# A change to a kernel

A Trainium2 kernel in raw Bass for eight cores. Each change is traced through the code before it is run; then its result is given, and at the end why.

## The inputs

From the reference program:

~~~python
kernel_name = 'mk_vit_tower_cls_d2_tok_img768_r4_a4e19a'
~~~

The reference program's inputs, by name, type and shape, before any split over the cores:

~~~text
x: float32 [16, 3, 128, 128]
cls_tok: float32 [1, 1, 192]
L0_tok_ln1_g: float32 [768]
L0_tok_ln1_b: float32 [768]
L0_tok_W: float32 [768, 192]
L0_tok_b: float32 [192]
L0_tok_ln2_g: float32 [192]
L0_tok_ln2_b: float32 [192]
L0_attn_Wq: float32 [192, 192]
L0_attn_Wk: float32 [192, 192]
L0_attn_Wv: float32 [192, 192]
L0_attn_Wo: float32 [192, 192]
L0_ffn_attn_q: float32 [4, 192, 768]
L0_ffn_attn_k: float32 [4, 192, 768]
L0_ffn_attn_v: float32 [4, 192, 768]
L0_ffn_attn_o: float32 [4, 768, 192]
L0_ffn_ffn_wi: float32 [4, 192, 768]
L0_ffn_ffn_wo: float32 [4, 768, 192]
L0_ffn_ln1: float32 [4, 192]
L0_ffn_ln2: float32 [4, 192]
L0_ffn_ln_f: float32 [192]
L0_ffn_rel_emb: float32 [32, 12]
L0_ffn_gate_w: float32 [2, 192, 8]
L0_ffn_moe_w1: float32 [2, 8, 192, 768]
L0_ffn_moe_w2: float32 [2, 8, 768, 192]
L1_attn_sc_token: float32 [1, 196, 192]
L1_attn_W_qkv: float32 [192, 576]
L1_attn_W_proj: float32 [192, 192]
L1_attn_b_proj: float32 [192]
L1_ffn_w_fc_sh: float32 [192, 192]
L1_ffn_w_proj_sh: float32 [192, 192]
L1_ffn_w1: float32 [8, 192, 192]
L1_ffn_w2: float32 [8, 192, 192]
L1_ffn_router_w: float32 [8, 192]
L1_ffn_balance_bias: float32 [8]
~~~

## The kernel

This version passes the check below. Parts that the changes do not touch are left out, as marked.

~~~python
import numpy as np
import concourse.bass as bass
from concourse import mybir
from contextlib import ExitStack
F32 = mybir.dt.float32
U32 = mybir.dt.uint32
ALU = mybir.AluOpType
ACT = mybir.ActivationFunctionType
AX = mybir.AxisListType
CORES = 8
ALL_IMAGES, SIDE, PATCH, COLORS = 16, 8, 16, 3
IMAGES = ALL_IMAGES // CORES
NP = SIDE * SIDE
N = NP + 1
T = IMAGES * N
# ... lines 16 to 18 left out
HEADS, DH, DK = 12, 16, 64
HP = 32
HG = 128 // HP
NG = HEADS // HG
F, FC = 768, 6
FH = FC // 2
HB = HEADS // 2
# ... lines 26 to 32 left out
NBUCKETS, MAX_DISTANCE = 32, 128
BK = 128 // NBUCKETS
BGROUPS = -(-N // BK)
# ... lines 36 to 47 left out
ENTRIES = [("tok", W), ("a_qv", 3 * D * 2), ("a_k", 2 * HP * HEADS), ("a_o", 2 * D)]
# ... lines 49 to 53 left out
ENTRIES += [("b_sc", 2 * SC + 2 * D), ("b_k", 2 * HP * HEADS), ("b_q", 2 * HP * HEADS), ("b_o", NG * D),
# ... lines 55 to 72 left out
def bucket_one_hot():
# ... lines 74 to 76 left out
    scale = np.float32(np.log(MAX_DISTANCE / exact))
    large = exact + (np.log(np.maximum(n, 1).astype(np.float32) / np.float32(exact)) / scale
# ... lines 79 to 81 left out
    return np.concatenate([np.pad(hot, ((0, 0), (b, 0)))[:, :2 * N - 1] for b in range(BK)], 0)
# ... lines 83 to 94 left out
class Count:
    def __init__(self, sem, per, start=0):
        self.sem, self.per, self.start = sem, per, start
    def at(self, step, n):
        return self.start + step * self.per + n
def wait(eng, c, step, n):
    if c.at(step, n) > 0:
        eng.wait_ge(c.sem, c.at(step, n))
def vit_tower(nc, a, out):
    ctx = ExitStack()
    with ctx:
# ... lines 106 to 109 left out
        def count(name, per=1, start=0):
            return Count(sem(name), per, start)
# ... lines 112 to 116 left out
        bw = sb("bw", [BK * NBUCKETS, 2 * N - 1 + BK * HEADS])
# ... lines 118 to 124 left out
        ug = sb("ug", [128, 2, T])
# ... lines 126 to 128 left out
        rstd = sb("rstd", [128, T])
        half_y = sb("half_y", [128, T])
        y_scaled = sb("y_scaled", [128, 2, T])
        rcol = sb("rcol", [N, IMAGES])
        bias = sb("bias", [N, HEADS, N])
        qT = sb("qT", [128, FC, T])
        kz = sb("kz", [128, FC, IMAGES, 2 * N])
        v = sb("v", [128, IMAGES, F])
        big = sb("big", [128, 9408])
        mx = sb("mx", [N, IMAGES, HEADS])
        sm = sb("sm", [N, IMAGES, HEADS])
# ... lines 140 to 158 left out
        def part(p, *shape):
# ... lines 160 to 166 left out
        P = part(N, 2, IMAGES, HB * N)
        PT = part(128, 2, IMAGES, HB * N)
        cT = part(128, FC, T)
        cR = part(128, 4, FH * N)
        hid = part(128, 4, FC, T)
        cwb = part(128, E, T)
        cut[0] = 0
        X = part(128, PIX)
        Xn = part(128, PIX)
        Xt = part(128, PJ, 128)
        yn = part(128, D0 + 2 * D1)
        cut[0] = 0
        aP = part(N, IMAGES, NG, HG * N)
        aR = part(128, IMAGES, NG * N)
        ayT = part(128, NG, T)
        q3 = part(128, NG * T)
        cut[0] = 0
        bP = part(N, IMAGES, HEADS, KT * SCH)
        bPT = part(SCH, 2, KT, 2 * N)
        kcat = part(128, NG, IMAGES, KEYS)
        cut[0] = 0
        r2 = part(128, E // 2 + 1, 3, T)
        rc = part(128, E // 2, 3, T)
        qz = kz.rearrange("p (g x) i n -> p g (x i n)", g=NG)[:, :, 0:IMAGES * HG * N].rearrange("p g (i n) -> p g i n", i=IMAGES)
        kT = kz.rearrange("p f i n -> p (f i n)")[:, 0:FC * T].rearrange("p (f t) -> p f t", f=FC)
        k3 = qT[:, 0:NG, :]
        yT = qT[:, NG:2 * NG, :]
        bR = qT[:, 0:NG, :]
        pick = ug_next[:, 0, 0:128]
        vz = v[:, :, 0:HEADS * HP].rearrange("p i (h d) -> p i h d", h=HEADS)
        vp = vz[0:N]
        vsp = v[0:SCH, :, HEADS * HP:2 * HEADS * HP].rearrange("p j (h d) -> p j h d", h=HEADS)
        bank = ctx.enter_context(nc.psum_tensor("bank", [128, 8, 512], F32))
# ... lines 200 to 214 left out
        t_var, t_rs = count("t_var"), count("t_rs")
# ... lines 216 to 224 left out
        l_mean = count("l_mean")
        l_xc = count("l_xc", 2)
        l_sq = count("l_sq", 2)
        l_var = count("l_var")
        l_rs = count("l_rs")
        l_done = count("l_done")
# ... lines 231 to 240 left out
        y_half, y_copy, y_0, y_1 = (count(f"y_{x}") for x in ("half", "copy", "0", "1"))
        n_u = count("n_u", 4)
        n_ug = count("n_ug", 4)
        n_sq = count("n_sq", 4, -2)
        n_ms = count("n_ms", 3, -1)
        n_rs = count("n_rs", 2)
        n_rc = count("n_rc")
        n_next = count("n_next", 4)
# ... lines 249 to 256 stand in the diff
        pt_full, pt_ev = count("pt_full", 4), count("pt_ev", 4)
        c_full, c_inv, c_ev = count("c_full", 4), count("c_inv", 4), count("c_ev", 4)
        f_up = count("f_up", 2)
        f_ev0, f_ev1 = count("f_ev0"), count("f_ev1")
        f_dn = count("f_dn")
        g_log, g_sub, g_exp, g_cw, g_cwt, g_cws = (count(f"g_{x}") for x in ("log", "sub", "exp", "cw", "cwt", "cws"))
        g_bc, g_bev = count("g_bc", 3), count("g_bev", 3)
        e_up, e_act = count("e_up", 2 * E), count("e_act", 2 * E)
        e_muld, e_mulp = count("e_muld", E), count("e_mulp", E)
        e_dn = count("e_dn", E - 1)
# ... lines 267 to 283 left out
        r_bc, r_mul = sem("r_bc"), sem("r_mul")
        r_rs, r_shared = sem("r_rs"), sem("r_shared")
        r_res = sem("r_res")
        v_step, a_step = sem("v_step"), sem("a_step")
        def over(x, n):
            return x.unsqueeze(1).broadcast_to([x.shape[0], n, x.shape[1]])
        def chunks(x, n):
            return x[:, 0:n * T].rearrange("p (j t) -> p j t", j=n)
# ... lines 292 to 298 stand in the diff
        SPREAD_BANKS = (6, 7, 2, 3)
        HIDDEN = [((p, k), (p + 1, k), (p + k, 2)) for p in range(0, E // 2, 2) for k in range(2)]
        GROUPS = [(i, g) for i in range(IMAGES) for g in range(NG)]
        def last_use(k):
            name = LOADS[k]
            if name == "tok":
                return t_y, 1
            if name == "a_qv":
# ... lines 307 to 309 left out
            if name == "a_o":
                return y_1.sem, y_1.at(OUTS["a"], 1)
            if name[0] == "o":
                y = y_1 if name[1] == "c" else y_0
                return y.sem, y.at(OUTS["o" + name[-1]], 1)
            if name[:2] == "wc":
                return y_1.sem, y_1.at(OUTS[f"f{name[-1]}"], 1)
            if name[:2] == "wf":
                layer = int(name[2])
                if layer in MOE_LAYERS:
                    return f_dn.sem, f_dn.at(MOE_LAYERS.index(layer), 1)
                return y_0.sem, y_0.at(OUTS[f"f{layer}"], 1)
            if name[0] == "w" and name[2] == "_":
                m, e = MOE_LAYERS.index(int(name[3])), int(name[5])
                if name[1] == "1":
                    return e_up.sem, e_up.at(m, 2 * e + 2)
                if e == E - 1 and m == 0:
                    return y_half.sem, y_half.at(HALVED[f"f{name[3]}"], 1)
                if e == E - 1:
                    return y_0.sem, y_0.at(OUTS[f"f{name[3]}"], 1)
                return e_dn.sem, e_dn.at(m, e + 1)
            c = {"q": q_full, "k": k_full, "v": v_full, "wi": f_up}[name[:-1]]
            return c.sem, c.at(int(name[-1]), c.per)
# ... lines 333 to 336 left out
        def heads_of(u):
            i, g, k = PAIRS[u]
            return [(g * HG + x, slice(x * HP, (x + 1) * HP)) for x in (k, k + 2)]
# ... lines 340 to 345 left out
        def _(sp):
# ... lines 347 to 354 left out
            def sources(name, slot):
# ... lines 356 to 360 left out
                if name == "a_o":
                    first = w[:, 0:D].rearrange("(g r) c -> r g c", g=2)
                    parts = []
                    for x in range(HG):
                        r, dst = slice(x * DH, (x + 1) * DH), slot[x * HP:x * HP + DH, 0:NG * 2 * D0]
# ... lines 366 to 395 left out
            for k, name in enumerate(LOADS):
# ... lines 397 to 400 left out
                if k == 0:
                    sp.dma_start(bw[:, :], a["buckets"]).then_inc(s_bw, 16)
# ... lines 403 to 415 left out
        def loaded(eng, name):
            k = LOAD[name]
            eng.wait_ge(s_w[k % RING], ARRIVED[name])
            return ring[:, k % RING, :]
        @block.gpsimd
        def _(pool):
# ... lines 422 to 441 left out
            pool.tensor_scalar(router, router, -1.0, None, ALU.mult).then_inc(c_cls, 1)
            pool.wait_ge(c_cls, 5)
            def times_gain(gain, layer):
                for c in range(2):
                    pool.tensor_scalar(ug_next[:, c, :], uT[:, c, :], vecs(gain, 2 * layer + c), None,
                                       ALU.mult).then_inc(n_next.sem, 1)
            for layer in range(LAYERS):
# ... lines 449 to 457 left out
                def by_head(u, x, op):
                    h, i = UNITS[u]
                    p = P[:, h, i, :].rearrange("p (h k) -> p h k", h=HB)
                    return pool.tensor_tensor(p, p, x[:, i, h * HB:(h + 1) * HB].unsqueeze(2).broadcast_to([N, HB, N]), op)
# ... lines 462 to 470 left out
                if layer in MOE_LAYERS:
                    m = MOE_LAYERS.index(layer)
                    for e in range(E):
                        wait(pool, g_bev, m, e // 3 + 1)
                        wait(pool, e_act, m, 2 * e + 2)
                        x = hid[:, slot(e), FH:FC, :]
                        pool.tensor_tensor(x, x, over(cwb[:, e, :], FH), ALU.mult).then_inc(e_mulp.sem, 1)
# ... lines 478 to 481 left out
            pool.memset(v[:, :, 0:2 * HEADS * HP].rearrange("p i (h d) -> p i h d", d=HP)[:, :, :, DH:DH + 1], 1.0).then_inc(c_mem, 1)
# ... lines 483 to 485 left out
            for k in range(2):
# ... lines 487 to 490 left out
                pool.tensor_tensor(y, y, bR[:, g0:g1, i * N:(i + 1) * N], ALU.mult).then_inc(b_nrm, 1)
            pool.wait_ge(r_sqr, 1)
            pool.wait_ge(r_rs, 1)
            pool.tensor_tensor(r2[:, 0, 0:2, :], r2[:, 0, 0:2, :], over(rstd[:, :], 2), ALU.mult).then_inc(r_shared, 1)
        @block.scalar
        def _(act):
            act.dma_start(X[:, 0:PIX // 2], a["patches"][:, 0:PIX // 2]).then_inc(s_x[0], 16)
            steps = [0]
            def power_of(dst, src, power, bias, scale, signal):
                steps[0] += 1
                act.activation(dst, src, ACT.Ln, bias=bias, scale=scale).then_inc(a_step, 1)
                act.wait_ge(a_step, steps[0])
                act.activation(dst, dst, ACT.Exp, scale=power).then_inc(signal, 1)
            def inverse_root(dst, src, eps, signal, scale=1.0):
                power_of(dst, src, -0.5, eps[:, :], scale, signal.sem)
# ... lines 506 to 513 left out
            for j in range(3):
                act.activation(Xt[:, j, :], bank[:, 0, j * 128:(j + 1) * 128], ACT.Identity,
                               scale=vecs("ln1_g", j), bias=vecs("ln1_b", j)).then_inc(t_xa, 1)
# ... lines 517 to 519 left out
            act.activation(hT[:, 0, :].rearrange("p (i n) -> p i n", n=N)[:, :, 1:N],
                           bank[:, 3, 0:128].rearrange("p (i n) -> p i n", n=NP), ACT.Identity,
                           scale=vecs("ln2_g"), bias=vecs("ln2_b")).then_inc(t_ha, 1)
            for s in range(2):
                act.wait_ge(t_bias, s + 1)
                k0, k1 = BSPLIT[s] * BK, min(N, BSPLIT[s + 1] * BK)
                act.activation(bias[:, :, k0:k1], bank[0:N, s, 0:(k1 - k0) * HEADS].rearrange("p (k h) -> p h k", h=HEADS),
                               ACT.Copy).then_inc(t_bev, 1)
            def column_root(layer, eps, scale=1.0):
                wait(act, n_ms, layer, 2)
                inverse_root(rcol[:, :], bank[0:N, 5, 0:IMAGES], eps[0:N], n_rc, scale=scale)
            def ln_block(k):
# ... lines 532 to 535 left out
                if k == 1:
                    inverse_root(rstd[:, :], bank[:, 7, 0:T], eps56, n_rs, scale=1.0 + EPS6)
                    column_root(0, eps56, scale=1.0 + EPS6)
                inverse_root(ln_rstd[:, :], bank[:, 7, 0:T], eps5, l_rs)
            def own_blocks(heads, src, signal):
                for h in heads:
                    r = slice(h * HP, (h + 1) * HP)
                    act.activation(qz[r, :, :, h * N:(h + 1) * N],
                                   src[r, 0:NG * T].rearrange("p (g i n) -> p g i n", g=NG, i=IMAGES),
                                   ACT.Copy).then_inc(signal, 1)
            ln_block(0)
            act.wait_ge(c_mem, 1)
            for i in range(IMAGES):
                act.wait_ge(a_s, i + 1)
                act.activation(aP[:, i].rearrange("p g (x q) -> p x g q", x=HG),
                               bank[0:N, A_SCORES[i]:A_SCORES[i] + HG, 0:NG * N].rearrange("p x (g q) -> p x g q", g=NG), ACT.Square,
                               scale=DH ** -0.5, bias=ones[0:N, 0:1]).then_inc(a_sqr, 1)
# ... lines 553 to 563 left out
            def t5_root(layer, which):
                wait(act, n_ms, layer, 1 + 2 * which)
                inverse_root(rstd[:, :], bank[:, 6 if which else 7, 0:T], eps6, n_rs)
                if not which and layer < LAYERS:
                    column_root(layer, eps6)
            def exp(layer, u):
                h, i = UNITS[u]
                wait(act, p_sub, layer, u + 1)
                act.activation(P[:, h, i, :], P[:, h, i, :], ACT.Exp).then_inc(p_exp.sem, 1)
            for layer in range(LAYERS):
                if layer:
                    t5_norm(layer, 0)
                else:
# ... lines 577 to 598 stand in the diff
                    t5_squares(layer, 1)
                    wait(act, f_up, layer, 1)
                    act.activation(hid[:, 0, 0:FH, :], chunks(bank[:, 4], FH), ACT.Relu).then_inc(f_ev0.sem, 1)
                    t5_root(layer, 1)
                else:
                    t5_norm(layer, 1)
                    m = MOE_LAYERS.index(layer)
                    wait(act, g_sub, m, 1)
                    act.activation(gw[:, :, 1:2], gw[:, :, 0:1], ACT.Exp).then_inc(g_exp.sem, 1)
                    ready(ACT.Gelu)
                    def spread_weights(k):
                        n = min(3, E - 3 * k)
                        wait(act, g_bc, m, k + 1)
                        act.activation(cwb[:, 3 * k:3 * k + n, :], chunks(bank[:, 6 + k % 2], n), ACT.Copy).then_inc(g_bev.sem, 1)
                    for e in range(E):
                        for s in range(2):
# ... lines 615 to 619 left out
                            act.activation(hid[:, slot(e), s * FH:(s + 1) * FH, :],
                                           chunks(bank[:, (0, 4)[e % 2] + s], FH), ACT.Gelu).then_inc(e_act.sem, 1)
# ... lines 622 to 626 left out
            for g in range(NG):
                act.wait_ge(b_sc, 1)
                for i in range(IMAGES):
                    act.activation(kcat[:, g, i, 0:SC], bank[:, g, 0:SC], ACT.Copy).then_inc(b_sca, 1)
# ... lines 631 to 634 left out
            act.activation(rq[:, :], bank[0:N, 3, 0:IMAGES], ACT.Copy, scale=DH ** -0.5).then_inc(b_rq, 1)
            act.wait_ge(b_rq, 1)
            def exps(u):
                i, s = u // HB, 2 * (u % HB)
                act.wait_ge(b_mx, u + 1)
                for k in range(2):
                    last = act.activation(bP[:, i, s + k, 0:KEYS], bank[0:N, 2 * (u % AHEAD) + k, 0:KEYS], ACT.Exp,
                                          scale=rq[:, i:i + 1] if undivided(u) else 1.0, bias=mx[:, i, s + k:s + k + 1])
# ... lines 643 to 648 left out
            for u in range(0, BU, 2):
# ... lines 650 to 653 left out
                act.activation(bPT[:, 0].rearrange("p t n -> p (t n)"), bank[0:SCH, transposed_bank(u), 0:KT * 2 * N],
                               ACT.Copy).then_inc(b_pa, 1)
# ... lines 656 to 663 left out
            power_of(rcol[:, :], bank[0:N, 5, 2 * IMAGES * E:2 * IMAGES * E + IMAGES], -0.5, eps5[0:N], 1.0, r_col)
            act.wait_ge(r_col, 1)
            for i in range(IMAGES):
                act.activation(lg[:, i, :], bank[0:N, 5, i * E:(i + 1) * E], ACT.Exp, scale=rcol[:, i:i + 1]).then_inc(r_exp, 1)
            wait(act, l_var, 3, 1)
            power_of(rstd[:, :], bank[:, 7, 0:T], -1.0, eps5[:, :], 1.0, r_rs)
            for p in range(E // 2 + 1):
                act.wait_ge(r_up, p + 1)
                n = 3 if p else 2
                act.activation(r2[:, p, 0:n, :], chunks(bank[:, p], n), ACT.Relu).then_inc(r_rel, 1)
# ... lines 674 to 676 left out
        def _(dve):
            steps = [0]
            def step(ins):
# ... lines 680 to 684 left out
            halves_of_x = [slice(h * PIX // 2, (h + 1) * PIX // 2) for h in range(2)]
# ... lines 686 to 688 left out
            step(last)
            dve.bn_aggr(out=mv[:, :], in_=st[:, :, :].rearrange("p s c -> p (s c)")).then_inc(t_var.sem, 1)
            wait(dve, t_rs, 0, 1)
            for h in range(2):
                dve.tensor_scalar(Xn[:, halves_of_x[h]], X[:, halves_of_x[h]], mv[:, 0:1], rs[:, :],
                                  ALU.subtract, ALU.mult).then_inc(t_xn, 1)
            dve.wait_ge(s_vec, NVECS)
            dve.wait_ge(t_tr, 2)
            for j in range(3, PJ):
                dve.tensor_scalar(Xt[:, j, :], bank[:, 1, (j - 3) * 128:(j - 2) * 128], vecs("ln1_g", j), vecs("ln1_b", j),
                                  ALU.mult, ALU.add).then_inc(t_xd, 1)
            dve.wait_ge(t_y, 1)
            yt = bank[:, 2, 0:D]
            step(dve.bn_stats(out=st[:, 0, :], in_=yt))
            dve.bn_aggr(out=mv[:, :], in_=st[:, 0, :]).then_inc(t_var.sem, 1)
            wait(dve, t_rs, 1, 1)
            for c0, c1, n in ((0, 0, D), (D, D0, D1)):
                dve.tensor_scalar(yn[:, c0:c0 + n], yt[:, c1:c1 + n], mv[:, 0:1], rs[:, :],
                                  ALU.subtract, ALU.mult).then_inc(t_yn, 1)
            dve.wait_ge(t_yt, 1)
            dve.tensor_scalar(hT[:, 1, :].rearrange("p (i n) -> p i n", n=N)[:, :, 1:N],
                              bank[:, 4, 0:128].rearrange("p (i n) -> p i n", n=NP), vecs("ln2_g", 1), vecs("ln2_b", 1),
                              ALU.mult, ALU.add).then_inc(t_hd, 1)
            def divided(layer):
                wait(dve, n_rs, layer, 2)
                wait(dve, n_ug, layer, 4)
                for c in range(2):
                    dve.tensor_tensor(xn[:, c, :], ug[:, c, :], rstd[:, :], ALU.mult).then_inc(g_xn.sem, 1)
            def ln_block(k, meanwhile=None):
# ... lines 718 to 722 left out
                if k == 1:
                    wait(dve, l_xc, k, 2)
                    for c in range(2):
                        dve.tensor_scalar(ug[:, c, :], xc[:, c, :], vecs("t5_ln1", c), None, ALU.mult).then_inc(n_ug.sem, 1)
                wait(dve, l_rs, k, 1)
                dve.tensor_tensor(uT[:, :, :], xc[:, :, :], over(ln_rstd[:, :], 2), ALU.mult).then_inc(l_done.sem, 1)
# ... lines 729 to 735 left out
            dve.tensor_tensor(k3, chunks(bank[:, 1], NG), over(ln_rstd[:, :], NG), ALU.mult).then_inc(a_kd, 1)
            dve.wait_ge(a_q, 1)
            dve.tensor_tensor(q3.rearrange("p (g t) -> p g t", g=NG), chunks(bank[:, 0], NG), over(ln_rstd[:, :], NG),
                              ALU.mult).then_inc(a_qr, 1)
            dve.wait_ge(a_v, 1)
            dve.wait_ge(c_mem, 3)
            dve.tensor_copy(vp[:, :, :, 0:DH], bank[0:N, 2, 0:IMAGES * D].rearrange("p (i h d) -> p i h d", i=IMAGES, h=HEADS)
                            ).then_inc(a_vd, 1)
            for i in range(IMAGES):
                dve.wait_ge(a_sqr, i + 1)
                p = aP[:, i].rearrange("p g (x q) -> p (g x) q", x=HG)
                dve.scalar_tensor_tensor(p, p, 1.0, over(causal, HEADS), ALU.add, ALU.mult).then_inc(a_p, 1)
            for i in range(IMAGES):
                dve.wait_ge(a_y, i + 1)
                dve.wait_ge(a_r, i + 1)
                dve.tensor_tensor(ayT[:, :, i * N:(i + 1) * N], bank[:, A_Y[i], 0:NG * N].rearrange("p (g q) -> p g q", g=NG),
                                  aR[:, i, :].rearrange("p (g q) -> p g q", g=NG), ALU.mult).then_inc(a_yd, 1)
# ... lines 753 to 757 left out
            def residual(layer, which, c, src):
                n = 2 * which + c + 1
                if which and layer not in MOE_LAYERS:
                    wait(dve, n_rs, layer, 2)
                    step(dve.tensor_tensor(y_scaled[:, c, :], src, rstd[:, :], ALU.mult))
# ... lines 763 to 767 left out
                    wait(dve, n_next, layer, n)
                if c:
                    add()
                if more:
                    gain = vecs("t5_ln1", 2 * (layer + 1) + c) if which else vecs("t5_ln2", 2 * layer + c)
                    dve.scalar_tensor_tensor(ug[:, c, :], src, gain, ug_next[:, c, :], ALU.mult, ALU.add).then_inc(n_ug.sem, 1)
                if not c:
                    add()
# ... lines 776 to 783 stand in the diff
                wait(dve, p_add, layer, u + 1)
                dve.tensor_reduce(mx[:, i, h * HB:(h + 1) * HB], P[:, h, i, :].rearrange("p (h k) -> p h k", h=HB), AX.X, ALU.max,
                                  negate=True).then_inc(p_max.sem, 1)
            def best_two(src, found=None):
                for i in range(IMAGES):
                    last = dve.max(top[:, i, :], src[:, i, :])
                step(last)
                if found:
# ... lines 792 to 794 left out
                step(last)
                step(dve.tensor_copy(idf[:, :, :], idx[:, :, :]))
            def one_hot(i, place, then, op, dst):
                if place:
                    return dve.tensor_scalar(dst[:, i, :], iot[:, i, :], idf[:, i, 1:2], then, ALU.is_equal, op)
                return dve.scalar_tensor_tensor(dst[:, i, :], iot[:, i, :], idf[:, i, 0:1], then, ALU.is_equal, op)
            dve.wait_ge(t_bev, 2)
            for layer in range(LAYERS):
                wait(dve, n_rs, layer, 1)
                if layer == 0:
# ... lines 805 to 811 stand in the diff
                    h, i = UNITS[u]
                    wait(dve, pt_full, layer, u + 1)
                    dve.tensor_copy(PT[0:N, h, i, :], bank[0:N, u, 0:HB * N]).then_inc(pt_ev.sem, 1)
                def contexts(u):
                    h, i = UNITS[u]
                    wait(dve, c_inv, layer, u + 1)
# ... lines 818 to 836 stand in the diff
                    residual(layer, 0, c, bank[:, c, 0:T])
                moe = layer in MOE_LAYERS
                if moe:
                    m = MOE_LAYERS.index(layer)
                    divided(layer)
                    wait(dve, n_rs, layer, 2)
                    for s, f_ev in enumerate((f_ev0, f_ev1)):
                        wait(dve, f_up, layer, s + 1)
                        dve.scalar_tensor_tensor(hid[:, DENSE, s * FH:(s + 1) * FH, :], chunks(bank[:, 4 + s], FH), 0.0,
                                                 over(rstd[:, :], FH), ALU.max, ALU.mult).then_inc(f_ev.sem, 1)
                else:
                    wait(dve, f_up, layer, 2)
                    dve.tensor_scalar(hid[:, 0, FH:FC, :], chunks(bank[:, 5], FH), 0.0, None, ALU.max).then_inc(f_ev1.sem, 1)
                if moe:
# ... lines 851 to 857 left out
                    for i in range(IMAGES):
                        last = one_hot(i, 1, gw[:, i, 1:2], ALU.mult, m2)
                    step(last)
# ... lines 861 to 863 left out
                    step(last)
                    dve.tensor_tensor(cw, m1[:, :, :], gw[:, :, 2:3].broadcast_to([N, IMAGES, E]), ALU.mult).then_inc(g_cw.sem, 1)
                    wait(dve, g_cwt, m, 1)
                    dve.tensor_copy(cwT[0:E, :], bank[0:E, 6, 256:256 + T]).then_inc(g_cws.sem, 1)
                    for e in range(E):
                        wait(dve, g_bev, m, e // 3 + 1)
                        wait(dve, e_act, m, 2 * e + 1)
                        x = hid[:, slot(e), 0:FH, :]
                        dve.tensor_tensor(x, x, over(cwb[:, e, :], FH), ALU.mult).then_inc(e_muld.sem, 1)
# ... lines 873 to 880 left out
            step(dve.tensor_tensor(xn[:, :, :], uT[:, :, :], over(rstd[:, :], 2), ALU.mult))
            for c in range(2):
                dve.scalar_tensor_tensor(hT[:, c, :], xn[:, c, :], vecs("ln_f", c), hT[:, c, :], ALU.mult, ALU.add).then_inc(f_res, 1)
            dve.wait_ge(c_mem, 7)
            dve.wait_ge(f_res, 2)
            def shared_values():
                dve.wait_ge(b_sc, 2)
                dve.tensor_copy(vsp[:, :, :, 0:DH], bank[0:SCH, 5, 0:2 * D].rearrange("p (j h d) -> p j h d", j=2, h=HEADS)
# ... lines 889 to 894 left out
            dve.tensor_tensor(kcat[:, :, :, SC:KEYS], bank[:, 4, 0:NG * T].rearrange("p (g i n) -> p g i n", g=NG, i=IMAGES),
                              by_token(slice(0, 128)), ALU.mult).then_inc(b_kd, 1)
            dve.wait_ge(b_qkv, 2)
            for h in (1, 3):
                r = slice(h * HP, (h + 1) * HP)
                dve.scalar_tensor_tensor(qz[r, :, :, h * N:(h + 1) * N],
                                         bank[r, 6, 0:NG * T].rearrange("p (g i n) -> p g i n", g=NG, i=IMAGES), DH ** -0.5,
                                         by_token(slice(h * HP, (h + 1) * HP)), ALU.mult, ALU.mult).then_inc(b_qd, 1)
            def largest(u):
                i, s = u // HB, 2 * (u % HB)
                dve.wait_ge(b_s, u + 1)
                b0 = 2 * (u % AHEAD)
                m = mx[:, i, s:s + 2]
                last = dve.tensor_reduce(m, bank[0:N, b0:b0 + 2, 0:KEYS], AX.X, ALU.max, negate=True)
                if undivided(u):
                    step(last)
                    dve.wait_ge(b_rq, 1)
                    last = dve.tensor_scalar(m, m, rq[:, i:i + 1], None, ALU.mult)
                last.then_inc(b_mx, 1)
            def raw(k):
                dve.wait_ge(b_y, (HB, 2 * HB - 2)[k])
                dve.tensor_copy(*context(*NORMED[k])).then_inc(b_raw, 1)
            for u in range(AHEAD):
                largest(u)
            dve.wait_ge(b_qkv, 4)
            dve.tensor_copy(vp[:, :, :, 0:DH], bank[0:N, 7, 0:IMAGES * D].rearrange("p (i h d) -> p i h d", i=IMAGES, h=HEADS)
                            ).then_inc(b_vd, 1)
            for u in range(BU):
                if u + AHEAD < BU and not u % 2:
                    largest(u + AHEAD)
                if u % 2:
# ... lines 926 to 929 left out
                    if u + AHEAD < BU:
                        largest(u + AHEAD)
                if u == HB:
# ... lines 933 to 937 left out
            dve.tensor_tensor(y, x, bR[:, g0:g1, i * N:(i + 1) * N], ALU.mult).then_inc(b_end, 1)
# ... lines 939 to 947 left out
            step(dve.tensor_scalar(lg[:, :, :], lg[:, :, :], 1.0, None, ALU.add))
            step(dve.reciprocal(lg[:, :, :], lg[:, :, :]))
            step(dve.tensor_tensor(cw, lg[:, :, :], over(vecs("balance", 0, E)[0:N], IMAGES), ALU.add))
            best_two(cw)
            for place, m in enumerate((m1, m2)):
                for i in range(IMAGES):
                    last = dve.scalar_tensor_tensor(m[:, i, :], iot[:, i, :], idf[:, i, place:place + 1], lg[:, i, :],
                                                    ALU.is_equal, ALU.mult)
            step(last)
            step(dve.tensor_tensor(m1[:, :, :], m1[:, :, :], m2[:, :, :], ALU.add))
            step(dve.reduce_sum(gw[:, :, 0], m1[:, :, :], AX.X))
            step(dve.tensor_scalar(gw[:, :, 0:1], gw[:, :, 0:1], 1e-20, None, ALU.add))
            step(dve.reciprocal(gw[:, :, 1:2], gw[:, :, 0:1]))
            dve.tensor_tensor(cw_by_tile, m1[:, :, :].unsqueeze(2).broadcast_to([N, IMAGES, HG, E]),
                              gw[:, :, 1:2].unsqueeze(2).broadcast_to([N, IMAGES, HG, E]), ALU.mult).then_inc(r_cw, 1)
            dve.wait_ge(r_rs, 1)
            dve.wait_ge(r_cwt, 1)
            dve.tensor_tensor(cwT[:, :], bank[:, 5, 256:256 + T], rstd[:, :], ALU.mult).then_inc(r_cws, 1)
            for p in range(E // 2):
                dve.wait_ge(r_sqr, p + 2)
                dve.wait_ge(r_bc, p + 1)
                spread = chunks(bank[:, SPREAD_BANKS[p]], 3)
                for a, b in ((0, 1), (1, 3)) if p == 0 else ((0, 3),):
                    dve.tensor_tensor(rc[:, p, a:b], r2[:, p + 1, a:b], spread[:, a:b], ALU.mult).then_inc(r_mul, 1)
# ... lines 972 to 976 left out
        def _(pe):
            def mm(dst, lhs, rhs, start, stop):
                return pe.matmul(dst, lhs, rhs, start=start, stop=stop)
# ... lines 980 to 982 left out
            def chunk1(b, terms, start=True, stop=True, at=0):
                for j, (w, x) in enumerate(terms):
                    half = (at + j) % 2
                    r = slice(half * D1, (half + 1) * D1)
# ... lines 987 to 995 left out
            def whole(b, w, x, at, n):
                for j in range(at, at + n):
                    last = mm(bank[:, b, 0:T], w[:, j * 128:(j + 1) * 128], x[:, j, :], j == 0, j == FC - 1)
                return last
            def back(name, b, w, x, n):
                for c, y in enumerate((y_0, y_1)):
                    for k in range(n):
                        at = (2 * k + c) * D0
                        last = mm(bank[:, b + c, 0:T], w[:, at:at + D0], x[:, k, :], k == 0, k == n - 1)
# ... lines 1005 to 1010 left out
            def column_moments(layer):
                for i in range(IMAGES):
                    n, dst = slice(i * N, (i + 1) * N), bank[0:N, 5, i:i + 1]
# ... lines 1014 to 1028 left out
            w = loaded(pe, "tok")
            mm(bank[:, 2, 0:D], ident, vecs("tok_b", 0, D), True, False)
            for j in range(PJ):
                if j < 3:
                    pe.wait_ge(t_xa, j + 1)
                else:
                    pe.wait_ge(t_xd, j - 2)
                last = mm(bank[:, 2, 0:D], Xt[:, j, :], w[:, j * D:(j + 1) * D], False, j == PJ - 1)
            last.then_inc(t_y, 1)
            pe.wait_ge(s_bw, 16)
# ... lines 1039 to 1045 stand in the diff
            pe.wait_ge(t_yn, 2)
            for c in range(2):
                last = pe.transpose(bank[:, 3 + c, 0:128], yn[:, c * 128:(c + 1) * 128], ident)
            last.then_inc(t_yt, 1)
            keep_warm(3, 5)
            def ln_mean(k):
                moments(6, hT).then_inc(l_mean.sem, 1)
            def ln_var(k):
# ... lines 1054 to 1060 left out
            def keys_and_queries(bk, wk, bq, wq, x, norm, signals):
                n = HEADS * HP
                for g in range(NG):
                    mm(bank[:, bk, g * T:(g + 1) * T], wk[:, g * 128:(g + 1) * 128], x[:, 0, :], g == 0, False)
                ln_var(norm)
                for g in range(NG):
                    mm(bank[:, bq, g * T:(g + 1) * T], wq[:, g * 128:(g + 1) * 128], x[:, 0, :], g == 0, False)
                for g in range(NG):
                    at, end = slice(n + g * 128, n + (g + 1) * 128), g == NG - 1
                    last_k = mm(bank[:, bk, g * T:(g + 1) * T], wk[0:D1, at], x[0:D1, 1, :], False, end)
                    last_q = mm(bank[:, bq, g * T:(g + 1) * T], wq[D1:128, at], x[D1:128, 1, :], False, end)
                last_k.then_inc(signals[0], 1)
                last_q.then_inc(signals[1], 1)
            def values(b, w, images=range(IMAGES)):
                for i in images:
                    dst, n = bank[0:N, b, i * D:(i + 1) * D], slice(i * N, (i + 1) * N)
                    mm(dst, uT[:, 0, n], w[:, 0:D], True, False)
                    last = mm(dst, uT[:, 1, n], w[:, D:2 * D], False, True)
                return last
            w, wk = loaded(pe, "a_qv"), loaded(pe, "a_k")
            wait(pe, l_xc, 0, 2)
            pe.wait_ge(t_bev, 2)
            keys_and_queries(1, wk, 0, w, xc, 0, (a_k, a_q))
            wait(pe, l_done, 0, 1)
            values(2, w[:, 2 * HEADS * HP:]).then_inc(a_v, 1)
            pe.wait_ge(a_qr, 1)
            pe.wait_ge(a_kd, 1)
            for i in range(IMAGES):
                if i:
                    pe.wait_ge(a_vd, 1)
                for g in range(NG):
                    for x in range(HG):
                        r = slice(x * HP, (x + 1) * HP)
# ... lines 1094 to 1109 left out
            w = loaded(pe, "a_o")
            keep_warm(4, 3)
            pe.wait_ge(a_yd, IMAGES)
            back("a", 0, w, ayT, NG)
            keep_warm(3, 3)
            pe.wait_ge(a_res, 2)
            ln_mean(1)
            keep_warm(5, 3)
            def project0(w, x, b, s, among=None):
                for j in range(FH):
                    if among and j == 1:
# ... lines 1121 to 1131 stand in the diff
            def squares(layer, which):
                if layer or which:
                    wait(pe, n_sq, layer, 2 * which + 2)
                    moments(6 if which else 7, sq).then_inc(n_ms.sem, 1)
                else:
                    ln_var(1)
# ... lines 1138 to 1187 stand in the diff
                       True, False)
                def values1(i):
                    for h in range(2):
                        r = slice(h * D1, (h + 1) * D1)
# ... lines 1192 to 1219 stand in the diff
                both_ev(2)
                whole(0, w, cT, 0, FH)
                whole(1, wc, cT, 0, FH)
                both_ev(4)
                whole(0, w, cT, FH, FH).then_inc(y_0.sem, 1)
                whole(1, wc, cT, FH, FH).then_inc(y_1.sem, 1)
                wi = loaded(pe, f"wi{layer}")
                wait(pe, n_ug, layer, 3)
                moe = layer in MOE_LAYERS
                project0(wi, ug, 4, 0)
                project0(wi, ug, 5, 1, (lambda: squares(layer, 1)) if moe else None)
                wait(pe, n_ug, layer, 4)
                project1_both(wi, ug, 4, f_up)
                if not moe:
                    squares(layer, 1)
                if layer not in MOE_LAYERS:
                    wf, wc, x = loaded(pe, f"wf{layer}"), loaded(pe, f"wc{layer}"), hid[:, 0]
                    wait(pe, f_ev0, layer, 1)
                    whole(2, wf, x, 0, FH)
                    wait(pe, f_ev1, layer, 1)
                    whole(2, wf, x, FH, FH).then_inc(y_0.sem, 1)
                    whole(3, wc, x, 0, FC).then_inc(y_1.sem, 1)
                    continue
                m, wf = MOE_LAYERS.index(layer), loaded(pe, f"wf{layer}")
                pe.wait_ge(c_cls, 3)
                wait(pe, g_xn, m, 1)
                def gates():
                    wait(pe, g_xn, m, 2)
                    for i in range(IMAGES):
                        n = slice(i * N, (i + 1) * N)
# ... lines 1250 to 1253 left out
                def two_up(g):
                    pair = [(e, loaded(pe, f"w1_{layer}_{e}"), (0, 4)[e % 2]) for e in (2 * g, 2 * g + 1)]
                    for e, w, b in pair:
# ... lines 1257 to 1261 left out
                        project0(w, xn, b, 0)
                        if e == 0:
                            gates()
                        project0(w, xn, b + 1, 1)
                    for e, w, b in pair:
                        project1_both(w, xn, b, e_up)
                def two_down(g):
                    pair = [(e, blocks(loaded(pe, f"w2_{layer}_{e}"), hid[:, slot(e)], FC), e == E - 1)
# ... lines 1270 to 1326 left out
            w = loaded(pe, "b_sc")
            wk = loaded(pe, "b_k")
            sc, wv = w[:, 0:2 * SC], w[:, 2 * SC:]
            n = HEADS * HP
            for g in range(NG):
                mm(bank[:, g, 0:SC], wk[:, g * 128:(g + 1) * 128], sc[:, 0:SC], True, False)
            for g in range(NG):
                r = slice(g % 2 * D1, (g % 2 + 1) * D1)
                last = mm(bank[:, g, 0:SC], wk[r, n + g * 128:n + (g + 1) * 128], sc[r, SC:2 * SC], False, True)
            last.then_inc(b_sc, 1)
            def shared_values(j):
                dst, s = bank[0:SCH, 5, j * D:(j + 1) * D], slice(j * SCH, (j + 1) * SCH)
# ... lines 1339 to 1345 left out
            keys_and_queries(4, wk, 6, loaded(pe, "b_q"), xc, 2, (b_qkv, b_qkv))
# ... lines 1347 to 1350 left out
            values(7, wv, (0,))
            def b_scores(u):
# ... lines 1353 to 1355 left out
                for j in range(2):
                    r, x = slice(j * D1, (j + 1) * D1), k + 2 * j
# ... lines 1358 to 1361 left out
            def b_transposed(u):
                i, s = u // HB, 2 * (u % HB)
# ... lines 1364 to 1381 left out
            def b_values(u):
                i, g, _ = PAIRS[u]
                rows_evicted(u)
                if u == HB:
                    pe.wait_ge(b_raw, 1)
                at = (i * NG + g) * N
                for t in range(KT):
                    rows, terms = probabilities(u, t)
                    for h, r, p in terms:
                        last = mm(bank[r, 7, at:at + N], vsp[:, t, h, :] if t < 2 else vz[0:N, i, h, :], p, t == 0, t == KT - 1)
# ... lines 1392 to 1405 left out
            values(7, wv, (1,)).then_inc(b_qkv, 1)
# ... lines 1407 to 1426 left out
            w = loaded(pe, "b_o")
            pe.wait_ge(b_nrm, 2)
            y = (y_0, y_1)
            for k in range(NG):
                if k == NG - 1:
                    pe.wait_ge(b_end, 1)
                for c in range(2):
                    at = (2 * k + c) * D0
                    last = mm(bank[:, c, 0:T], w[:, at:at + D0], yT[:, k, :], k == 0, k == NG - 1)
# ... lines 1436 to 1442 left out
            w = loaded(pe, "shared")
# ... lines 1444 to 1450 left out
            for i in range(IMAGES):
                t, dst = slice(i * N, (i + 1) * N), bank[0:N, 5, i * E:(i + 1) * E]
# ... lines 1453 to 1455 left out
            for i in range(IMAGES):
                t, dst = slice(i * N, (i + 1) * N), bank[0:N, 5, 2 * IMAGES * E + i:2 * IMAGES * E + i + 1]
# ... lines 1458 to 1461 left out
            pairs = [loaded(pe, f"pair{p}") for p in range(E // 2)]
            rows = [slice(k * D1, (k + 1) * D1) for k in range(2)]
            for q, of in enumerate(HIDDEN):
                for j, (p, part) in enumerate(of):
                    mm(bank[:, q + 1, j * T:(j + 1) * T], pairs[p][:, part * D0:(part + 1) * D0], xc[:, 0, :], j == 0, False)
# ... lines 1467 to 1474 left out
            w = loaded(pe, "shared")[:, 4 * D0:]
# ... lines 1476 to 1485 left out
            for j in range(3):
                for q, of in enumerate(HIDDEN):
                    if q >= 2 and j == 0:
                        pe.wait_ge(r_rel, q + 1)
                    p, part = of[j]
                    r, e = slice(q * HP, (q + 1) * HP), E + p if part == 2 else 2 * p + part
# ... lines 1492 to 1495 left out
            terms = [[(down[p][:, part * D:(part + 1) * D], rc[:, q, j, :]) for j, (p, part) in enumerate(of)]
# ... lines 1497 to 1511 left out
def _padded(x):
    y = np.zeros((x.shape[0], HEADS, HP), x.dtype)
    y[:, :, :DH] = x.reshape(x.shape[0], HEADS, DH)
# ... lines 1515 to 1533 left out
    for layer in range(LAYERS):
# ... lines 1535 to 1539 left out
    for m, layer in enumerate(MOE_LAYERS):
# ... lines 1541 to 1581 left out
~~~

## The check

Each version is built for the chip and then run in the instruction-level simulator with its race detector on. The run must end, and the outputs must be finite and agree with the reference within bounds. A version can fail by a data race, a semaphore race, a deadlock, NaN or inf, wrong values, a read of memory that it has not written, or a refusal by the build. The simulator fills memory that was never written with NaN and refuses most reads of bytes that still belong to an earlier tile. The race detector takes semaphore waits and drains, with what follows from them, as order. Queue order serves between TensorE's matmuls and transposes, except in the row-tile case below; on another engine it does not order a compute instruction's write after an earlier compute instruction's read, whatever the distance. It also counts as data races, when nothing orders them, two engines on one PSUM bank and 32-partition quadrant, reads included; two matmuls from different row tiles of one tiling mode into one bank and quadrant; and two Pool instructions in which different Q7 cores both read or both write the same 16 partitions, the cores being counted from each operand's start partition. A wait on an engine's compute instruction covers its earlier compute instructions. Most reads of SBUF or PSUM bytes last written under another tensor's name are refused, padding included.

## Change 1, to the kernel above

~~~diff
--- before.py
+++ after.py
@@ -249,8 +249,8 @@
         g_xn = count("g_xn", 2)
         q_full, q_ev = count("q_full", 2), count("q_ev", 2)
         k_full, k_ev = count("k_full", 2), count("k_ev", 2)
-        v_full, v_act, v_dve = count("v_full", 4), count("v_act", 3), count("v_dve")
-        s_part, s_full = count("s_part", 4), count("s_full", 4)
+        v_full, v_ev = count("v_full", 4), count("v_ev", 4)
+        s_full = count("s_full", 4)
         p_add = count("p_add", 4)
         p_max, p_sub = count("p_max", 4), count("p_sub", 4)
         p_exp = count("p_exp", 4)
@@ -292,7 +292,7 @@
         A_SCORES, A_Y, A_SUMS = (4, 0), (4, 6), (5, 7)
         UNITS = [(h, i) for h in range(2) for i in range(IMAGES)]
         VBANK = ((4, 5), (6, 7))
-        V_DONE = ((v_act, 1), (v_act, 2), (v_dve, 1), (v_act, 3))
+        V_ORDER = (0, 2, 1, 3)
         BU = HB * IMAGES
         PAIRS = [(0, g, k) for k in range(2) for g in range(NG)] + [(1, g, k) for g in range(NG) for k in range(2)]
         AHEAD = 3
@@ -577,22 +577,21 @@
                     act.wait_ge(c_mem, 4)
                 for h in range(2):
                     wait(act, q_full, layer, h + 1)
-                    act.activation(qT[:, h * FH:(h + 1) * FH, :], chunks(bank[:, h], FH), ACT.Copy).then_inc(q_ev.sem, 1)
+                    act.activation(qT[:, h * FH:(h + 1) * FH, :], chunks(bank[:, 2 * h], FH), ACT.Copy).then_inc(q_ev.sem, 1)
                 def values(u):
                     h, i = UNITS[u]
                     wait(act, v_full, layer, 2 * i + h + 1)
                     act.activation(v[0:N, i, h * HB * DK:(h + 1) * HB * DK], bank[0:N, VBANK[h][i], 0:HB * DK], ACT.Copy,
-                                   scale=rcol[:, i:i + 1]).then_inc(v_act.sem, 1)
+                                   scale=rcol[:, i:i + 1]).then_inc(v_ev.sem, 1)
                 def inverse_sums(u):
                     wait(act, c_full, layer, u + 1)
                     power_of(cR[:, u, :], bank[:, 4 + u, FH * N:2 * FH * N], -1.0, 0.0, 1.0, c_inv.sem)
                 wait(act, n_rc, layer, 1)
                 for u in range(3):
                     exp(layer, u)
-                values(0)
+                    values(V_ORDER[u])
+                values(V_ORDER[3])
                 exp(layer, 3)
-                values(1)
-                values(3)
                 for u in range(4):
                     inverse_sums(u)
                 if layer not in MOE_LAYERS:
@@ -776,8 +775,8 @@
             def biased(layer, u):
                 h, i = UNITS[u]
                 wait(dve, s_full, layer, u + 1)
-                dve.scalar_tensor_tensor(P[:, h, i, :], bank[0:N, u, 0:HB * N], rcol[:, i:i + 1],
-                                         bias[:, h * HB:(h + 1) * HB, :].rearrange("p h k -> p (h k)"),
+                dve.scalar_tensor_tensor(P[:, h, i, :].rearrange("p (k x) -> p k x", k=2), bank[0:N, 2 * (u % 2):2 * (u % 2) + 2, 0:FH * N], rcol[:, i:i + 1],
+                                         bias[:, h * HB:(h + 1) * HB, :].rearrange("p (k j) q -> p k (j q)", k=2),
                                          ALU.mult, ALU.add).then_inc(p_add.sem, 1)
             def largest(layer, u):
                 h, i = UNITS[u]
@@ -805,7 +804,7 @@
                     dve.wait_ge(c_mem, 4)
                 for h in range(2):
                     wait(dve, k_full, layer, h + 1)
-                    dve.tensor_tensor(kT[:, h * FH:(h + 1) * FH, :], chunks(bank[:, 2 + h], FH), over(rstd[:, :], FH),
+                    dve.tensor_tensor(kT[:, h * FH:(h + 1) * FH, :], chunks(bank[:, 2 * h + 1], FH), over(rstd[:, :], FH),
                                       ALU.mult).then_inc(k_ev.sem, 1)
                 wait(dve, n_rc, layer, 1)
                 def transposed(u):
@@ -818,19 +817,15 @@
                     dve.tensor_tensor(cT[:, h * FH:(h + 1) * FH, i * N:(i + 1) * N],
                                       bank[:, 4 + u, 0:FH * N].rearrange("p (j n) -> p j n", j=FH),
                                       cR[:, u, :].rearrange("p (j n) -> p j n", j=FH), ALU.mult).then_inc(c_ev.sem, 1)
-                for u in range(4):
+                for u in range(3):
                     biased(layer, u)
                     largest(layer, u)
                 transposed(0)
-                transposed(1)
-                h, i = UNITS[2]
-                wait(dve, v_full, layer, 2 * i + h + 1)
-                dve.tensor_scalar(v[0:N, i, h * HB * DK:(h + 1) * HB * DK], bank[0:N, VBANK[h][i], 0:HB * DK], rcol[:, i:i + 1], None,
-                                  ALU.mult).then_inc(v_dve.sem, 1)
-                transposed(2)
-                contexts(0)
-                transposed(3)
+                biased(layer, 3)
+                largest(layer, 3)
                 for u in range(1, 4):
+                    transposed(u)
+                for u in range(4):
                     contexts(u)
                 for c in range(2):
                     wait(dve, (y_0, y_1)[c], OUTS[f"o{layer}"], 1)
@@ -1039,7 +1034,8 @@
             for s in range(2):
                 for g in range(BSPLIT[s], BSPLIT[s + 1]):
                     k = (g - BSPLIT[s]) * BK * HEADS
-                    last = mm(bank[0:N, s, k:k + BK * HEADS], bw[:, N - 1 - g * BK:2 * N - 1 - g * BK], bw[:, 2 * N - 1:],
+                    last = mm(bank[0:N, s, k:k + BK * HEADS], bw[:, N - 1 - g * BK:2 * N - 1 - g * BK],
+                              bw[:, 2 * N - 1:].rearrange("p (b j k) -> p b k j", j=FH, k=2),
                               True, True)
                 last.then_inc(t_bias, 1)
             keep_warm(4, 5)
@@ -1121,11 +1117,11 @@
                         among()
                     k = s * FH + j
                     mm(bank[:, b, j * T:(j + 1) * T], w[:, k * 128:(k + 1) * 128], x[:, 0, :], j == 0, False)
-            def project1_both(w, x, b, signal):
+            def project1_both(w, x, b, signal, step=1):
                 for j in range(FH):
                     for s in range(2):
                         r = slice(s * D1, (s + 1) * D1)
-                        last = mm(bank[:, b + s, j * T:(j + 1) * T], w[r, F + j * 128:F + (j + 1) * 128], x[r, 1, :],
+                        last = mm(bank[:, b + s * step, j * T:(j + 1) * T], w[r, F + j * 128:F + (j + 1) * 128], x[r, 1, :],
                                   False, j == FH - 1)
                         if j == FH - 1:
                             last.then_inc(signal.sem, 1)
@@ -1138,50 +1134,49 @@
             def transposed(layer, u):
                 h, i = UNITS[u]
                 wait(pe, p_exp, layer, u + 1)
+                wait(pe, p_add, layer, 3 + u // 2)
                 for k in range(HB):
                     last = pe.transpose(bank[0:N, u, k * N:(k + 1) * N], P[:, h, i, k * N:(k + 1) * N], ident[0:N, 0:N])
                 last.then_inc(pt_full.sem, 1)
             def contexts(layer, u):
                 h, i = UNITS[u]
                 wait(pe, pt_ev, layer, u + 1)
-                wait(pe, V_DONE[u][0], layer, V_DONE[u][1])
+                wait(pe, v_ev, layer, V_ORDER.index(u) + 1)
                 p = PT[:, h, i, :]
                 for k in range(2):
                     mm(bank[k * DK:(k + 1) * DK, 4 + u, FH * N:2 * FH * N], ones[:, 0:DK],
-                       p.rearrange("p (j k q) -> p k j q", j=FH, k=2)[:, k], True, True)
+                       p[:, k * FH * N:(k + 1) * FH * N], True, True)
                 for x in range(HB):
                     j, k = divmod(x, 2)
                     at = (h * HB + x) * DK
-                    last = mm(bank[k * DK:(k + 1) * DK, 4 + u, j * N:(j + 1) * N], v[:, i, at:at + DK], p[:, x * N:(x + 1) * N],
+                    last = mm(bank[k * DK:(k + 1) * DK, 4 + u, j * N:(j + 1) * N], v[:, i, at:at + DK], p[:, (k * FH + j) * N:(k * FH + j + 1) * N],
                               True, True)
                 last.then_inc(c_full.sem, 1)
-            def scores(layer, h, part):
-                if part:
-                    wait(pe, s_part, layer, 2 * h + 2)
+            def scores(layer, u):
+                h, i = UNITS[u]
+                n = slice(i * N, (i + 1) * N)
                 for j in range(FH):
-                    for i in range(IMAGES):
-                        k, n = (part + i) % 2, slice(i * N, (i + 1) * N)
-                        r, x = slice(k * DK, (k + 1) * DK), 2 * j + k
-                        last = mm(bank[0:N, 2 * h + i, x * N:(x + 1) * N], qT[r, h * FH + j, n], kT[r, h * FH + j, n], True, True)
-                        if j == FH - 1:
-                            last.then_inc((s_full if part else s_part).sem, 1)
+                    for k in range(2):
+                        r = slice(k * DK, (k + 1) * DK)
+                        last = mm(bank[0:N, 2 * (u % 2) + k, j * N:(j + 1) * N], qT[r, h * FH + j, n], kT[r, h * FH + j, n], True, True)
+                last.then_inc(s_full.sem, 1)
             for layer in range(LAYERS):
                 wq = loaded(pe, f"q{layer}")
                 wait(pe, n_ug, layer, 1)
+                wk = loaded(pe, f"k{layer}")
                 project0(wq, ug, 0, 0)
                 if layer and layer - 1 == MOE_LAYERS[0]:
                     add_halves(f"f{layer - 1}", 2)
-                project0(wq, ug, 1, 1)
+                project0(wk, ug, 1, 0)
                 squares(layer, 0)
                 column_moments(layer)
-                wk = loaded(pe, f"k{layer}")
                 if layer:
                     wait(pe, n_u, layer - 1, 4)
+                project0(wq, ug, 2, 1)
+                project0(wk, ug, 3, 1)
                 wait(pe, n_ug, layer, 2)
-                for s in range(2):
-                    project0(wk, ug, 2 + s, s)
-                project1_both(wk, ug, 2, k_full)
-                project1_both(wq, ug, 0, q_full)
+                project1_both(wk, ug, 1, k_full, 2)
+                project1_both(wq, ug, 0, q_full, 2)
                 wv = loaded(pe, f"v{layer}")
                 def values0(h, i):
                     mm(bank[0:N, VBANK[h][i], 0:F // 2], ug[:, 0, i * N:(i + 1) * N], wv[:, h * F // 2:(h + 1) * F // 2],
@@ -1192,28 +1187,31 @@
                         mm(bank[0:N, VBANK[h][i], 0:F // 2], ug[r, 1, i * N:(i + 1) * N], wv[r, F:F + F // 2],
                            False, True).then_inc(v_full.sem, 1)
                 values0(0, 0)
-                for h in range(2):
-                    wait(pe, k_ev, layer, h + 1)
-                    wait(pe, q_ev, layer, 2)
-                    scores(layer, h, 0)
-                for h in range(2):
-                    scores(layer, h, 1)
+                for u in range(2):
+                    wait(pe, k_ev, layer, u + 1)
+                    wait(pe, q_ev, layer, u + 1)
+                    scores(layer, u)
                 values0(1, 0)
+                wait(pe, p_add, layer, 1)
+                scores(layer, 2)
                 wait(pe, n_rs, layer, 1)
                 wait(pe, n_rc, layer, 1)
                 if layer == 0:
                     wait(pe, l_rs, 1, 1)
                 values0(0, 1)
-                values0(1, 1)
+                wait(pe, p_add, layer, 2)
+                scores(layer, 3)
                 values1(0)
                 transposed(layer, 0)
+                values0(1, 1)
                 transposed(layer, 1)
                 values1(1)
+                contexts(layer, 0)
                 transposed(layer, 2)
-                contexts(layer, 0)
+                contexts(layer, 1)
                 transposed(layer, 3)
-                for u in range(1, 4):
-                    contexts(layer, u)
+                contexts(layer, 2)
+                contexts(layer, 3)
                 w, wc = loaded(pe, f"o{layer}"), loaded(pe, f"oc{layer}")
                 def both_ev(n):
                     wait(pe, c_ev, layer, n)
~~~

### Trace

**Step 1. The hunks.**
- Counts: `v_act`, `v_dve` and `s_part` go; `v_ev` (4 per layer) comes; `s_full` stays at 4.
- `V_DONE` becomes `V_ORDER = (0, 2, 1, 3)`.
- ACT: q is read from banks 0 and 2; all four value evictions are on ACT, between the exps.
- DVE `biased`: reads two banks, `2*(u%2)` and the next, 195 columns each; bias is split as (k j).
- DVE: k is read from banks 1 and 3. `biased(3)` comes after `transposed(0)`; the value eviction goes.
- PE bias matmul: the moving columns are permuted.
- `project1_both`: bank step argument.
- PE `transposed`: extra `p_add` wait. `contexts`: `v_ev` wait and new head columns. `scores`: per unit.
- PE layer start: q in banks 0 and 2, k in banks 1 and 3. Half-1 projections now lie between the `n_u` wait and the second `n_ug` wait.
- PE attention order is rewritten.

**Step 2. Head order.** The bias moving operand is `"p (b j k) -> p b k j"` with j=3, k=2. Its 48 columns per group give b=8, that is 4 key columns times 2 halves. Within a half, position k*3+j holds head 2j+k. `scores` puts head 2j+k at bank offset k, column block j. `biased` writes P at k*195+j*65 and takes bias as `(k j) q`: the same position. `contexts` takes `x = 2j+k` for v and `p[:, (k*FH+j)*N:...]` for the probabilities. For x=3, j=1 and k=1 give position 4, which holds head 3. The sums for row half k take `p[:, k*195:(k+1)*195]`, in j order, matching output columns j*65. The max and subtract act per position, so any fixed permutation serves. The values agree.

**Step 3. New operands.** `bank[0:N, b:b+2, 0:195]` is one PSUM tensor input; P and bias are SBUF inputs or outputs starting at partition 0, and `rcol` is a pointer scalar there. Each matmul output stays in one bank. This is legal.

**Step 4. Row tiles in scores.** k=0 uses rows 0-63 and bank `2*(u%2)`; k=1 uses rows 64-127 and the next bank. For u=0 these are banks 0 and 1, for u=1 banks 2 and 3. Two row tiles never share a bank within a unit, and unit 2 repeats unit 0's mapping. `project1_both` with step 2 puts the halves in banks 1/3 and 0/2, one row tile each. No collision between row tiles.

**Step 5. Score banks.** Unit 0 waits for `k_ev` 1 and `q_ev` 1, which close the reads of banks 1 and 0. Unit 1 waits for count 2 of each, closing 3 and 2; its own operands are h=0. Unit 2 (h=1) rewrites 0/1 after `p_add` 1, with h=1 operands covered by the earlier waits. Unit 3 rewrites 2/3 after `p_add` 2. `transposed` writes bank u: units 0 and 1 wait for `p_add` 3, so bank 0/1 scores have been read; units 2 and 3 wait for `p_add` 4. These are closed.

**Step 6. Values and contexts.** `v_full` order is (h0,i0), (h1,i0), (h0,i1), (h1,i1). ACT waits for 1, 2, 3, 4 in the order 0, 2, 1, 3. `V_ORDER.index(u)+1` gives 1, 3, 2, 4 for u=0..3. Context u writes bank 4+u, which is `VBANK[h][i]` for that unit, and waits for exactly that eviction.

**Step 7. Is there a cycle?** DVE: biased 0, 1, 2, then transposed 0 needs `pt_full` 1. PE reaches that transpose after scores 3 (`p_add` 2), and it needs `p_add` 3 and `p_exp` 1. ACT gives exp 0 before any value. exp 1 follows values(0), which needs `v_full` 1 from `values1(0)`, issued before transpose 0. PE transpose 1 needs exp 1; `values1(1)` follows it, and ACT's values(1) waits there after exp 2. PE transpose 2 needs `p_exp` 3 and `p_add` 4. DVE gives `p_add` 4 after evicting transpose 0. exp 3 follows values(3), already fed. No cycle appears.

**Step 8. Layer start, banks 2 and 3.** The passing order wrote these banks after `wait(pe, n_ug, layer, 2)`. Now the code has `wait(pe, n_u, layer - 1, 4)`, `project0(wq, ug, 2, 1)`, `project0(wk, ug, 3, 1)`, and only then that wait. Does the `n_u` wait cover every DVE read of these banks? In `residual` with c=1, `add()` runs first, and after it `dve.scalar_tensor_tensor(ug[:, c, :], src, gain, ...)` increments `n_ug`. The body of `add` is left out; its place and the pairing of counts indicate that it gives `n_u`. Thus `n_u` 4 can arrive while the later read of `src` is still to come.

**Step 9. Where is src?** After a dense layer, `y_scaled` is computed from the bank under `step`; if `src` is then replaced by it, the bank reads have ended before `add()`. Dense layers probably survive. After an MoE layer no such copy is printed. Expert up-projections take banks 0, 1, 4, 5, and the weights' spread takes 6 and 7, which leaves 2 and 3 for the output. `add_halves(f"f{layer - 1}", 2)` names 2 as well, as the first bank of that pair. The residual call itself is in left-out lines, but either bank is rewritten by the moved projections. So PE starts a bank-wide overwrite while DVE may still read `src` for `ug[:, 1, :]`.

**Step 10. Could anything else order it?** Queue order on DVE does not help, because the wait is on the earlier instruction. Between the `n_u` wait and the two `project0` calls stands no other wait. `loaded(pe, "k...")` moved earlier and concerns the ring only. The PSUM notes of the Trainium skill say that a TensorE write and a VectorE read on one bank and quadrant collide; the detector counts that as a data race whatever the timing.

**Step 11. Layer 0 and the ring.** Layer 0 has no `n_u` wait. Its `ug` comes from `ln_block(1)` with `n_ug` 1, and banks 2 and 3 were evicted far earlier. Loading `wk` before `add_halves` needs a ring slot whose last use came before; the last expert weight of the first MoE layer ends at `y_half`, so no circular need is visible.

**Step 12. Weighing.** Head permutation, score bank reuse and the new attention order hold. The remaining fault is the pair of half-1 projections after an MoE layer, unordered with the last DVE read of the c=1 residual bank. It rests on the inferred source bank and the `add()` signal. It is independent of timing for the detector. The forecast is a data race on bank 2 or 3.

Verdict before the run: it fails with a data race (chance of passing: 27 in 100).

### Result

The version failed with a data race.

~~~text
PsumBankConflict: PSUM bank conflict (core 0): PE WRITE(bank) and the earlier DVE READ(bank) both use PSUM bank 3, partitions 0-31, and nothing orders them: the earlier instruction is DVE instruction #114 and engine PE is only synchronized with DVE instructions through #113.
Prior Instruction I-1133 : DVE TensorScalarPtr out=[dt.float32@ug_set+130:[[260, 128], [1, 130]]] in=[dt.float32@bank_set+1536:[[4096, 128], [1, 130]], dt.float32@vec_set+27:[[286, 128], [1, 1]], dt.float32@ug_next_set+130:[[260, 128], [1, 130]]] op0=AluOpType.mult reverse0=False op1=AluOpType.add reverse1=False apply_transpose=False is_tensor_scalar_addr=False is_scalar_tensor_tensor=True is_tensor_tensor_scan=False negate_second_output=False  update:S[n_ug]++1
Current Instruction I-2320 :  PE Matmult out=[dt.float32@bank_set+1536:[[4096, 128], [1, 130]]] in=[dt.float32@ug_set:[[260, 128], [1, 130]], dt.float32@ring_set+18816:[[23040, 128], [1, 128]]] start_tensor_calc=True stop_tensor_calc=False tile_size=(128, 128) tile_position=(0, 0) 
~~~

## Trying a fix

Steps 8 and 9 found it. DVE #114 is the `n_ug` read of bank 3 (offset 1536 = 3*512); PE, synchronized only through #113, is in `project0(wk, ug, 3, 1)`. That write needs `n_ug` 2 first. Bank 2's reads come earlier.

~~~diff
--- before.py
+++ after.py
@@ -1174,6 +1174,6 @@
                     wait(pe, n_u, layer - 1, 4)
                 project0(wq, ug, 2, 1)
+                wait(pe, n_ug, layer, 2)
                 project0(wk, ug, 3, 1)
-                wait(pe, n_ug, layer, 2)
                 project1_both(wk, ug, 1, k_full, 2)
                 project1_both(wq, ug, 0, q_full, 2)
~~~

The wait on `n_ug` 2 now stands before `project0(wk, ug, 3, 1)` writes bank 3, so the last DVE read of that bank is ordered. That read needs nothing from the moved projection, and the counts stay as they were, so no cycle is added. `project0(wq, ug, 2, 1)` stays covered by the `n_u` wait. The remaining risk is a second fault in the new attention order or behind left-out lines; the recount of the banks found none. Chance of passing: 87 in 100.

The patched version passed the check.

The run confirms the order on bank 3 and shows no second fault behind it; the patched version was not run on a chip. The patch cures the fault: only `project0(wk, ug, 3, 1)` moves behind the wait for `n_ug` 2. It gives up the overlap of that projection with the c=1 read. `project0(wq, ug, 2, 1)` keeps its early place, and the printed code shows no other place to mend. That the reads of bank 2 end before `n_u` 4 rests on left-out lines, namely the body of `add` and the residual call; the passing run bears it out.

## Why change 1 failed

The rule that decides the case is that two engines on one PSUM bank and quadrant need an order between them. It stands in the check and in the PSUM page of the Trainium skill. Before the change, `wait(pe, n_ug, layer, 2)` stood ahead of `project0(wk, ug, 2 + s, s)` and protected both banks.

On a chip. By that page a chip is exposed too: an overlap raises `PSUM_COLLISION` and can spoil the read, and a matmul landing first overwrites `src`.

The trace in hindsight. Step 8 decided it, and steps 9 and 10 carried it to the missing order between PE and DVE. The body of `add()` in step 8, the source bank in step 9, and the claims in step 11 about earlier evictions and the ring rested on left-out lines or inference. The result settles the open doubt of "bank 2 or 3": the pair is on bank 3, and the source is read directly from PSUM with no `y_scaled` copy, as step 9 expected after an MoE layer. The patched version supports the closings on head order, score banks and the absence of a cycle. The trace named no second fault, and the run showed none.

To carry over. When matmuls into a PSUM bank are moved ahead of a semaphore wait, find the last instruction of each other engine that reads or writes the bank and check that the waits that remain cover that very instruction, since a signal from the instruction just before it does not.
